# A change to a kernel

A Trainium2 kernel in Tile. Each change is traced through the code before it is run; then its result is given, and at the end why.

## The inputs

The reference program's inputs, by name, type and shape:

~~~text
x: float32 [32, 256, 256]
ctx_1024: float32 [32, 256, 256]
L0_xattn_Wq: float32 [256, 256]
L0_xattn_Wk: float32 [256, 256]
L0_xattn_Wv: float32 [256, 256]
L1_xattn_norm1_w: float32 [256]
L1_xattn_norm1_b: float32 [256]
L1_xattn_norm2_w: float32 [256]
L1_xattn_norm2_b: float32 [256]
L1_xattn_norm3_w: float32 [256]
L1_xattn_norm3_b: float32 [256]
L1_xattn_gamma1: float32 [256]
L1_xattn_gamma2: float32 [256]
L1_xattn_fc1_w: float32 [4, 256]
L1_xattn_fc1_b: float32 [4]
L1_xattn_fc2_w: float32 [256, 4]
L1_xattn_fc2_b: float32 [256]
~~~

## The kernel

This version passes the check below.

~~~python
from contextlib import ExitStack
import concourse.bass as bass
import concourse.tile as tile
from concourse import mybir
from concourse._compat import with_exitstack
from concourse.masks import make_identity
F32 = mybir.dt.float32
I32 = mybir.dt.int32
AF = mybir.ActivationFunctionType
ALU = mybir.AluOpType
AX = mybir.AxisListType
PSUM = bass.MemoryType.PSUM
P = 128
D = 256
NC = D // P
NH = 16
DK = D // NH
FH = 4
EPS = 1e-5
QB = 4
SL = 32
@with_exitstack
def tile_xattn_seq(
    ctx: ExitStack,
    tc: tile.TileContext,
    x: bass.AP,
    mem: bass.AP,
    wq: bass.AP,
    wk_w: bass.AP,
    wv: bass.AP,
    n1w: bass.AP,
    n1b: bass.AP,
    n2w: bass.AP,
    n2b: bass.AP,
    n3w: bass.AP,
    n3b: bass.AP,
    g1: bass.AP,
    g2: bass.AP,
    fc1w: bass.AP,
    fc1b: bass.AP,
    fc2w: bass.AP,
    fc2b: bass.AP,
    out: bass.AP,
):
    nc = tc.nc
    B = x.shape[0]
    NQ = B // QB
    NT = B * NC
    TQ = QB * NC
    NM, NK = FH + 1, FH + 2
    ctx.enter_context(tc.manual_schedule())
    const = ctx.enter_context(tc.tile_pool(name="const", bufs=1))
    small = ctx.enter_context(tc.tile_pool(name="small", bufs=3))
    ps = ctx.enter_context(tc.tile_pool(name="ps", bufs=2, space=PSUM))
    l0_stage, l0_psum, ps1_stage = (ExitStack() for _ in range(3))
    wk = ctx.enter_context(tc.tile_pool(name="work", bufs=2, side="right"))
    ld = ctx.enter_context(tc.tile_pool(name="ld", bufs=4, side="right"))
    l0 = l0_stage.enter_context(tc.tile_pool(name="l0", bufs=1))
    ps0 = l0_psum.enter_context(tc.tile_pool(name="ps0", bufs=1, space=PSUM))
    def bank(tag, name):
        return ps.tile([P, NC, D], F32, tag=tag, name=name)
    x_all = const.tile([P, B, NC, D], F32)
    skip = x_all.rearrange("p b t d -> p (b t) d")
    cq_of = {}
    def by_tokens(src):
        return src.rearrange("b (p t) d -> p b t d", t=NC)
    def load_c(q, first=0, queue=nc.sync):
        if q not in cq_of:
            cq_of[q] = ld.tile([P, QB, NC, D], F32, tag="cq", name=f"cq_{q}")
        n = 1 if first else QB
        lo = q * QB + (1 if first == 2 else 0)
        hi = q * QB + (1 if first == 1 else QB)
        queue.dma_start(cq_of[q][:, lo - q * QB : hi - q * QB], by_tokens(mem[lo:hi]))
    def load_x(lo, hi):
        nc.sync.dma_start(x_all[:, lo:hi], by_tokens(x[lo:hi]))
    load_x(0, 1)
    load_c(0, 1)
    w_nat = {}
    for name, w in (("q", wq), ("k", wk_w), ("v", wv)):
        w_nat[name] = wk.tile([P, NC, D], F32, tag="e", name=f"w{name}_nat", bufs=4)
        nc.scalar.dma_start(w_nat[name], w.rearrange("(c p) d -> p c d", p=P))
    vec = l0.tile([4 * NC, P], F32)
    def load_vec(i, v):
        nc.sync.dma_start(vec[NC * i : NC * (i + 1), :], v.rearrange("(c p) -> c p", p=P))
    load_vec(0, n1w)
    load_c(0, 2)
    for i, v in enumerate((n1b, n2w, n2b)):
        load_vec(i + 1, v)
    fc1_nat = l0.tile([FH, D], F32)
    nc.sync.dma_start(fc1_nat, fc1w)
    fc2_nat = l0.tile([P, NC, FH], F32)
    nc.sync.dma_start(fc2_nat, fc2w.rearrange("(c p) h -> p c h", p=P))
    m5 = const.tile([NM, D], F32)
    nc.sync.dma_start(m5[FH:NM, :], fc2b.unsqueeze(0))
    load_c(1)
    def rows(name, v, n):
        t = (l0 if name == "w3r" else const).tile([n, D], F32, name=name)
        nc.sync.dma_start(t, v.partition_broadcast(n))
        return t
    w3r = rows("w3r", n3w, NM)
    k6 = const.tile([NK, D], F32)
    nc.sync.dma_start(k6[NM:NK, :], n3b.unsqueeze(0))
    fc1b_bc = l0.tile([P, FH], F32)
    nc.sync.dma_start(fc1b_bc, fc1b.partition_broadcast(P))
    g1r, g2r = rows("g1r", g1, NM), rows("g2r", g2, NM)
    load_c(2)
    w2_bc = const.tile([P, D], F32)
    nc.sync.dma_start(w2_bc, n2w.partition_broadcast(P))
    tail = const.tile([NM, D], F32)
    nc.gpsimd.memset(tail, 0.0)
    nc.sync.dma_start(tail[FH:NM, :], n3b.unsqueeze(0))
    bias2 = const.tile([NM, D], F32)
    nc.gpsimd.memset(bias2, 0.0)
    nc.sync.dma_start(bias2[FH:NM, :], n2b.unsqueeze(0))
    load_x(1, 2 * QB)
    load_c(3)
    for q in range(2, NQ):
        load_x(q * QB, (q + 1) * QB)
    zeros = l0.tile([P, D], F32)
    nc.vector.memset(zeros, 0.0)
    idle = bank("et", "p_idle")
    for i in range(4):
        nc.tensor.matmul(idle[:, i % NC, :], zeros[:, 0:P], zeros, start=True, stop=True)
    ident = const.tile([P, P], F32)
    make_identity(nc, ident)
    wqT = l0.tile([P, NC, D], F32)
    wkT = l0.tile([P, NC, D], F32)
    wvT = l0.tile([P, NC, D], F32)
    v1 = l0.tile([P, NC, NH, SL], F32)
    nc.gpsimd.memset(v1, 0.0)
    nc.gpsimd.memset(v1[:, :, :, DK : DK + 1], 1.0)
    ones = l0.tile([P, P], F32)
    nc.gpsimd.memset(ones, 1.0)
    qT = l0.tile([P, QB, D], F32)
    kT = l0.tile([P, QB, D], F32)
    qmT = l0.tile([P, 2, D], F32)
    m_all = l0.tile([P, 2, NC, QB, SL], F32)
    nc.gpsimd.memset(m_all, 0.0)
    row_of = l0.tile([P, SL], F32)
    nc.vector.tensor_reduce(row_of, ident.rearrange("p (h c) -> p c h", c=SL), AX.X, ALU.add)
    half_of = l0.tile([P, 2], F32)
    nc.vector.tensor_reduce(
        half_of, row_of.rearrange("p (e c) -> p e c", c=DK), AX.X, ALU.add
    )
    q_half = l0.tile([P, 2], F32)
    nc.vector.tensor_scalar_mul(q_half, half_of, DK**-0.5)
    ones_at = DK, 0
    att = const.tile([P, NC, D], F32)
    g_sl = const.tile([P, 2, NC, QB, SL], F32)
    n_all = const.tile([P, NQ, NC, QB, NM], F32)
    fc1T = const.tile([P, NC, SL], F32)
    nc.gpsimd.memset(fc1T, 0.0)
    nc.gpsimd.memset(g_sl, 0.0)
    nc.gpsimd.memset(g_sl[:, :, :, :, FH:NM], 1.0)
    def turned(src, tag, name, psum=None):
        pt = psum(f"pt_{name}") if psum else bank(tag, f"pt_{name}")
        for dc in range(NC):
            for t in range(NC):
                nc.tensor.transpose(
                    pt[:, dc, t * P : (t + 1) * P], src[:, t, dc * P : (dc + 1) * P], ident
                )
        return pt
    def statistics(st, src):
        for t in range(NC):
            nc.vector.bn_stats(st[:, t, :], src[:, t, :])
    def moments(st, n, name, eng=None):
        eng = eng or nc.gpsimd
        def t(what, c=1, bufs=2):
            return small.tile([P, n, c], F32, tag=f"{what}{n}", name=f"{what}_{name}", bufs=bufs)
        sm, df, sq, v4, ve, nm = t("sm", 2), t("df"), t("sq"), t("v4"), t("ve"), t("nmean")
        rs, nmr = t("rs", 1, 3), t("nmr", 1, 3)
        eng.tensor_sub(df, st[:, :, 1:2], st[:, :, 4:5])
        eng.tensor_add(sm, st[:, :, 1:3], st[:, :, 4:6])
        eng.tensor_mul(sq, df, df)
        eng.tensor_scalar(v4, sm[:, :, 1:2], 4.0 / D, 4 * EPS, ALU.mult, ALU.add)
        eng.tensor_add(ve, v4, sq)
        nc.gpsimd.tensor_tensor(
            rs.rearrange("p n o -> p (n o)"),
            ve.rearrange("p n o -> p (n o)"),
            neg_half[:, 0:n],
            ALU.pow,
        )
        def product():
            eng.tensor_scalar(nm, sm[:, :, 0:1], -0.5, 0.0, ALU.mult, ALU.add)
            eng.tensor_mul(nmr, nm, rs)
        if eng is nc.gpsimd:
            product()
            return rs, nmr
        return rs, nmr, product
    neg_half = const.tile([P, 2 * TQ], F32)
    nc.gpsimd.memset(neg_half, -0.5)
    st_of, mc_of, mx_of = {}, {}, {}
    def st_tile(q):
        if q not in st_of:
            st_of[q] = small.tile([P, 2, QB, NC, 6], F32, tag="st", name=f"st_{q}", bufs=5)
        return st_of[q]
    def stats_c(n):
        q, b = n // QB, n % QB
        statistics(st_tile(q - 1)[:, 0, b], cq_of[q][:, b])
    def stats_x(n):
        q, b = n // QB, n % QB
        statistics(st_tile(q)[:, 1, b], x_all[:, n])
    def flat(st):
        return st.rearrange("p b t c -> p (b t) c")
    def moments_c(q):
        rn = moments(flat(st_of[q - 1][:, 0]), TQ, f"c{q}")
        for b in range(QB):
            mc_of[q * QB + b] = *rn, b * NC
    def moments_ahead(q):
        rs, nmr, product = moments(flat(st_of[q - 1][:, 0]), TQ, f"c{q}", nc.vector)
        for b in range(QB):
            mc_of[q * QB + b] = rs, nmr, b * NC
        return product
    def moments_x(q, lo, hi):
        rn = moments(flat(st_of[q][:, 1, lo:hi]), (hi - lo) * NC, f"x{q}_{lo}")
        for b in range(lo, hi):
            mx_of[q * QB + b] = *rn, (b - lo) * NC
    def first_moments(lo, hi):
        q, a, b = lo // QB, lo % QB, (hi - 1) % QB + 1
        rs, nmr, product = moments(
            flat(st_of[q][:, 1, a:b]), (hi - lo) * NC, f"x{q}_{a}", nc.vector
        )
        def ends():
            product()
            for n in range(lo, hi):
                mx_of[n] = rs, nmr, (n - lo) * NC
                norm_x(n)
        return ends
    def moments_both(q):
        rn = moments(st_of[q].rearrange("p k b t c -> p (k b t) c"), 2 * TQ, f"b{q}")
        for b in range(QB):
            mc_of[(q + 1) * QB + b] = *rn, b * NC
            mx_of[q * QB + b] = *rn, TQ + b * NC
    def norm_c(n):
        rs, nmr, i = mc_of.pop(n)
        for t in range(NC):
            row = cq_of[n // QB][:, n % QB, t, :]
            nc.gpsimd.tensor_scalar(
                row, row, rs[:, i + t, :], nmr[:, i + t, :], ALU.mult, ALU.add
            )
    def even_normed(*ns):
        for n in ns:
            rs, nmr, i = mc_of[n]
            row = cq_of[n // QB][:, n % QB, 0, :]
            nc.gpsimd.tensor_scalar(row, row, rs[:, i, :], nmr[:, i, :], ALU.mult, ALU.add)
    def odd_normed(*ns):
        for n in ns:
            rs, nmr, i = mc_of[n]
            row = cq_of[n // QB][:, n % QB, 1, :]
            nc.scalar.activation(
                row, row, AF.Identity, bias=nmr[:, i + 1, :], scale=rs[:, i + 1, :]
            )
    def norm_x(n):
        rs, nmr, i = mx_of.pop(n)
        row = x_all[:, n, 0, :]
        nc.gpsimd.tensor_scalar(row, row, rs[:, i, :], nmr[:, i, :], ALU.mult, ALU.add)
        row = x_all[:, n, 1, :]
        nc.scalar.activation(
            row, row, AF.Identity, bias=nmr[:, i + 1, :], scale=rs[:, i + 1, :]
        )
    nxT_of, nfT_of, col_of, eT_of, e_of = {}, {}, {}, {}, {}
    def turn_c(n, copy=nc.vector.tensor_copy, psum=None):
        q, b = n // QB, n % QB
        if b == 0:
            nxT_of[q] = wk.tile([P, QB, NC, D], F32, tag="nxT", name=f"nxT_{q}", bufs=2)
        copy(nxT_of[q][:, b], turned(cq_of[q][:, b], "tp", f"c_{n}", psum))
    def by_columns(psum, name, weights, moving, copy=nc.vector.tensor_copy):
        pg = psum(f"p{name}")
        for kc in range(NC):
            for b in range(QB):
                nc.tensor.matmul(
                    pg[SL * b : SL * (b + 1), 0, :],
                    weights(kc, b),
                    moving[:, b, kc, :],
                    start=(kc == 0),
                    stop=(kc == NC - 1),
                )
        t = wk.tile([P, D], F32, tag="col", name=f"col_{name}", bufs=3)
        copy(t, pg[:, 0, :])
        return t
    def tokens_first(psum, src, name):
        pt = psum(f"pt_{name}")
        for t in range(NC):
            nc.tensor.transpose(pt[:, 0, t * P : (t + 1) * P], src[:, t * P : (t + 1) * P], ident)
        return pt[:, 0, :].rearrange("p (t b c) -> p t b c", t=NC, c=SL)
    x0T = wk.tile([P, NC, D], F32, tag="nfT", name="x0T", bufs=3)
    c0T = wk.tile([P, NC, D], F32, tag="nfT", name="c0T", bufs=3)
    nc.vector.tensor_copy(x0T, turned(x_all[:, 0], "tp", "x0"))
    nc.scalar.copy(wqT, turned(w_nat["q"], "tp", "wq"))
    nc.vector.tensor_copy(c0T, turned(cq_of[0][:, 0], "et", "c0"))
    nc.scalar.copy(wkT, turned(w_nat["k"], "et", "wk"))
    def project(what, wt, src, k):
        pp = bank("tp", f"pp_{what}{k}")
        for dc in range(NC):
            nc.tensor.matmul(
                pp[:, 0, :],
                wt[:, dc, P * k : P * (k + 1)],
                src[:, dc, :],
                start=(dc == 0),
                stop=(dc == NC - 1),
            )
        return pp[:, 0, :]
    def project_queries(k, by_scalar):
        pp = project("q", wqT, x0T, k)
        for e in range(2):
            dst = qT[:, 2 * k + e, :]
            if by_scalar:
                nc.scalar.activation(
                    dst, pp, AF.Identity, bias=zeros[:, 0:1], scale=q_half[:, e : e + 1]
                )
            else:
                nc.vector.tensor_scalar(
                    dst, pp, half_of[:, e : e + 1], DK**-0.5, ALU.mult, ALU.mult
                )
    def project_keys(k):
        pp = project("k", wkT, c0T, k)
        for e in range(2):
            at = ones_at[e]
            nc.scalar.activation(
                kT[:, 2 * k + e, :],
                pp,
                AF.Identity,
                bias=row_of[:, at : at + 1],
                scale=half_of[:, e : e + 1],
            )
    def turn_values():
        nc.scalar.copy(wvT, turned(w_nat["v"], "tp", "wv"))
    def project_values(t, copy):
        pp = bank("tp", f"pp_v{t}")
        for dc in range(NC):
            nc.tensor.matmul(
                pp[:, t, :],
                c0T[:, dc, t * P : (t + 1) * P],
                wvT[:, dc, :],
                start=(dc == 0),
                stop=(dc == NC - 1),
            )
        copy(v1[:, t, :, 0:DK], pp[:, t, :].rearrange("p (h e) -> p h e", e=DK))
    def pair_products(*pairs):
        for t in range(NC):
            for p, lhs, rhs, dst in pairs:
                for i in range(2):
                    r = SL * (p % 2 * 2 + i)
                    nc.tensor.matmul(
                        dst[i][:, t, :],
                        lhs[r : r + SL, t * P : (t + 1) * P],
                        rhs[r : r + SL, :],
                        start=True,
                        stop=True,
                    )
    head_banks = [0]
    def four_banks(name):
        at = head_banks[0]
        head_banks[0] = (at + QB) % 6
        return [
            ps0.tile([P, NC, D], F32, tag=f"h{i}", name=f"{name}_{i}")
            if i < QB
            else bank("et", f"{name}_{i}")
            for i in ((at + n) % 6 for n in range(QB))
        ]
    spare = [0]
    def free_bank(name):
        spare[0] += 1
        i = 2 + spare[0] % 2
        return ps0.tile([P, NC, D], F32, tag=f"h{i}", name=name)
    def head_of(j, i):
        return 8 * (j // 2) + 2 * i + j % 2
    def head_queries(j):
        sq = four_banks(f"sq{j}")
        qk = qT[:, j, :], kT[:, j, :]
        pair_products((0, *qk, sq[0:2]), (1, *qk, sq[2:4]))
        return sq
    def head_maxima(j, sq, heads):
        for i in heads:
            nc.vector.tensor_reduce(
                m_all[:, j % 2, :, i, ones_at[j % 2]], sq[i], AX.X, ALU.max, negate=True
            )
    def head_less(j):
        pm = bank("tp", f"pm_{j}")
        for t in range(NC):
            nc.tensor.transpose(
                pm[:, 0, t * P : (t + 1) * P],
                m_all[:, j % 2, t].rearrange("p b c -> p (b c)"),
                ident,
            )
        return lambda: nc.vector.tensor_add(qmT[:, j % 2, :], pm[:, 0, :], qT[:, j, :])
    def head_keys(j):
        sk = four_banks(f"sk{j}")
        kq = kT[:, j, :], qmT[:, j % 2, :]
        pair_products((0, *kq, sk[0:2]), (1, *kq, sk[2:4]))
        eT_of[j] = wk.tile([P, QB, NC, D], F32, tag="eTq", name=f"eT_h{j}", bufs=2)
        for i in range(QB):
            nc.scalar.activation(eT_of[j][:, i], sk[i], AF.Exp)
    def tp_bank(name):
        return bank("tp", name)
    def head_values(j, copy=nc.scalar.copy):
        col_of[j] = by_columns(
            tp_bank,
            f"h{j}",
            lambda kt, i: v1[:, kt, head_of(j, i), :],
            eT_of.pop(j),
            copy,
        )
    def head_turned(j):
        pa = tokens_first(tp_bank, col_of.pop(j), f"h{j}")
        def weighted():
            rd = small.tile([P, NC, QB, 1], F32, tag="rdh", name=f"rd_h{j}")
            nc.vector.reciprocal(rd, pa[:, :, :, DK : DK + 1])
            nc.vector.tensor_mul(
                att.rearrange("p t (k i e d) -> p t k i e d", i=QB, e=2, d=DK)[
                    :, :, j // 2, :, j % 2, :
                ],
                pa[:, :, :, 0:DK],
                rd.to_broadcast([P, NC, QB, DK]),
            )
        return weighted
    vecT = l0.tile([P, 4 * NC], F32)
    f1T = l0.tile([P, NC * FH], F32)
    wq2 = const.tile([P, NC], F32)
    bq = const.tile([P, NC], F32)
    fc1b_all = const.tile([P, FH], F32)
    b1f = l0.tile([P, NC, FH], F32)
    att_scale = D**-0.5
    w1c, b1c, w2c, b2c = (vecT[:, NC * i : NC * (i + 1)] for i in range(4))
    def setup_fc1():
        pt = bank("tp", "pt_vec")
        nc.tensor.transpose(pt[:, 0, 0 : 4 * NC], vec, ident[0 : 4 * NC, 0 : 4 * NC])
        for dc in range(NC):
            nc.tensor.transpose(
                pt[:, 1, dc * FH : (dc + 1) * FH],
                fc1_nat[:, dc * P : (dc + 1) * P],
                ident[0:FH, 0:FH],
            )
        nc.scalar.copy(vecT, pt[:, 0, 0 : 4 * NC])
        nc.scalar.copy(f1T, pt[:, 1, 0 : NC * FH])
        for dc in range(NC):
            pf = f1T[:, dc * FH : (dc + 1) * FH]
            for dst, v, factor in ((fc1T[:, dc, 0:FH], w1c, 2.0), (b1f[:, dc, :], b1c, 1.0)):
                nc.gpsimd.tensor_scalar(
                    dst, pf, v[:, dc : dc + 1], factor, ALU.mult, ALU.mult
                )
    def setup_queries():
        w1s = l0.tile([P, NC], F32)
        nc.gpsimd.tensor_scalar(w1s, w1c, 2 * att_scale, 0.0, ALU.mult, ALU.add)
        nc.gpsimd.tensor_mul(bq, b2c, w1s)
        nc.gpsimd.tensor_mul(wq2, w2c, w1s)
        nc.gpsimd.tensor_scalar(wq2, wq2, 2.0, 0.0, ALU.mult, ALU.add)
        nc.gpsimd.tensor_scalar(w2_bc, w2_bc, 2.0, 0.0, ALU.mult, ALU.add)
    def setup_bias():
        pb = bank("tp", "p_b1f")
        for dc in range(NC):
            nc.tensor.matmul(
                pb[:, 0, 0:FH], ones, b1f[:, dc, :], start=(dc == 0), stop=(dc == NC - 1)
            )
        nc.vector.tensor_add(fc1b_all, pb[:, 0, 0:FH], fc1b_bc)
    m5c = l0.tile([NM, D], F32)
    m5_sum = l0.tile([NM, 1], F32)
    m5_nmean = l0.tile([NM, 1], F32)
    def setup_m():
        pt = bank("tp", "pt_m5")
        for dc in range(NC):
            nc.tensor.transpose(pt[0:FH, 0, dc * P : (dc + 1) * P], fc2_nat[:, dc, :], ident)
        nc.scalar.copy(m5[0:FH, :], pt[0:FH, 0, :])
    def setup_rows():
        nc.vector.tensor_reduce(m5_sum, m5, AX.X, ALU.add)
        nc.gpsimd.tensor_scalar(m5_nmean, m5_sum, -1.0 / D, 0.0, ALU.mult, ALU.add)
        nc.gpsimd.tensor_scalar(m5c, m5, m5_nmean, 0.0, ALU.add, ALU.add)
        nc.gpsimd.tensor_mul(k6[0:NM, :], m5c, w3r)
    mkT = l0.tile([P, NC, NM + NK], F32)
    outer = l0.tile([P, NC, NM * NM + NK * NK], F32)
    gram_m = const.tile([P, 1, NM, NM], F32)
    gram_k = const.tile([P, 1, NK, NK], F32)
    def setup_outer():
        pt = bank("tp", "pt_mk")
        for dc in range(NC):
            for src, n, at in ((m5c, NM, 0), (k6, NK, NM)):
                nc.tensor.transpose(
                    pt[:, dc, at : at + n], src[:, dc * P : (dc + 1) * P], ident[0:n, 0:n]
                )
        nc.vector.tensor_copy(mkT, pt[:, :, 0 : NM + NK])
        for dc in range(NC):
            for n, at, to in ((NM, 0, 0), (NK, NM, NM * NM)):
                v = mkT[:, dc, at : at + n]
                nc.gpsimd.tensor_mul(
                    outer[:, dc, to : to + n * n].rearrange("p (i j) -> p i j", j=n),
                    v.unsqueeze(2).to_broadcast([P, n, n]),
                    v.unsqueeze(1).to_broadcast([P, n, n]),
                )
    def setup_gram():
        pg = free_bank("p_gram")
        for dc in range(NC):
            nc.tensor.matmul(
                pg[:, 0, 0 : NM * NM + NK * NK],
                ones,
                outer[:, dc, :],
                start=(dc == 0),
                stop=(dc == NC - 1),
            )
        nc.vector.tensor_scalar_mul(
            gram_m.rearrange("p o i j -> p (o i j)"), pg[:, 0, 0 : NM * NM], 1.0 / D
        )
        nc.vector.tensor_scalar_mul(
            gram_k.rearrange("p o i j -> p (o i j)"),
            pg[:, 0, NM * NM : NM * NM + NK * NK],
            att_scale,
        )
    w_out = const.tile([P, D], F32)
    nc.gpsimd.memset(w_out, 0.0)
    def output_gammas():
        nc.vector.tensor_mul(g1r, g1r, g2r)
        nc.vector.tensor_mul(g2r, g2r, m5)
    def output_bias():
        nc.vector.tensor_mul(tail, tail, g1r)
        nc.vector.tensor_add(g2r, g2r, tail)
    def output_rows():
        nc.vector.tensor_add(g2r, g2r, bias2)
        nc.vector.tensor_mul(g1r, g1r, k6[0:NM, :])
        for j in range(QB):
            nc.sync.dma_start(w_out[SL * j : SL * j + NM, :], g2r)
            nc.sync.dma_start(w_out[SL * j + NM : SL * j + 2 * NM, :], g1r)
    on_scalar = nc.scalar.copy
    by_vector = nc.vector.tensor_copy
    def stats(*ns):
        for n in ns:
            stats_c(n)
    project_queries(0, False)
    project_keys(0)
    turn_values()
    stats(0, 1)
    sq = head_queries(0)
    head_maxima(0, sq, range(QB))
    setup_m()
    project_keys(1)
    project_queries(1, True)
    setup_rows()
    sq = head_queries(1)
    less = head_less(0)
    head_maxima(1, sq, (0,))
    less()
    head_maxima(1, sq, (1, 2, 3))
    setup_fc1()
    project_values(0, on_scalar)
    head_keys(0)
    setup_queries()
    stats(2)
    head_less(1)()
    setup_outer()
    stats(3)
    project_values(1, by_vector)
    moments_c(0)
    even_normed(0, 1, 2, 3)
    sq = head_queries(2)
    stats(4)
    head_maxima(2, sq, (0, 1))
    head_values(0)
    setup_bias()
    head_maxima(2, sq, (2, 3))
    head_keys(1)
    odd_normed(0, 1)
    weighted = head_turned(0)
    stats(5)
    head_less(2)()
    weighted()
    sq = head_queries(3)
    stats(6)
    head_maxima(3, sq, range(QB))
    head_values(1)
    odd_normed(2, 3)
    head_keys(2)
    weighted = head_turned(1)
    stats(7)
    moments_c(1)
    even_normed(4, 5, 6, 7)
    head_less(3)()
    weighted()
    setup_gram()
    head_keys(3)
    stats(8, 9)
    head_values(2, by_vector)
    turn_c(0, by_vector, free_bank)
    turn_c(1, by_vector, free_bank)
    weighted = head_turned(2)
    stats(10)
    weighted()
    odd_normed(4, 5)
    head_values(3)
    turn_c(2, on_scalar, free_bank)
    odd_normed(6, 7)
    stats(11)
    c_ends = moments_ahead(2)
    head_turned(3)()
    turn_c(3, on_scalar, free_bank)
    load_c(4)
    turn_c(4, on_scalar)
    turn_c(5, on_scalar)
    l0_psum.close()
    ps1 = ps1_stage.enter_context(
        tc.tile_pool(name="ps1", bufs=2, space=PSUM, reuse_waits="tile")
    )
    def sm_bank(name):
        return ps1.tile([P, NC, D], F32, tag="sm", name=name)
    def add_attention(lo, hi):
        nc.gpsimd.dma_start(
            x_all[:, lo:hi],
            att.unsqueeze(1).to_broadcast([P, hi - lo, NC, D]),
            accum_op=ALU.add,
        )
    def turn_x(n):
        px = turned(x_all[:, n], "tp", f"x_{n}")
        nfT_of[n] = wk.tile([P, NC, D], F32, tag="nfT", name=f"nfT_{n}", bufs=3)
        for dc in range(NC):
            nc.scalar.activation(
                nfT_of[n][:, dc, :],
                px[:, dc, :],
                AF.Identity,
                bias=bq[:, dc : dc + 1],
                scale=wq2[:, dc : dc + 1],
            )
    def scale_skip(n):
        nc.gpsimd.tensor_mul(
            x_all[:, n], x_all[:, n], w2_bc.unsqueeze(1).to_broadcast([P, NC, D])
        )
    def cross_scores(n):
        nxT, nfT = nxT_of[n // QB][:, n % QB], nfT_of.pop(n)
        sc = ps1.tile([P, NC, D], F32, tag="s", name=f"sc_{n}")
        for qt in range(NC):
            for dc in range(NC):
                nc.tensor.matmul(
                    sc[:, qt, :],
                    nfT[:, dc, qt * P : (qt + 1) * P],
                    nxT[:, dc, :],
                    start=(dc == 0),
                    stop=(dc == NC - 1),
                )
        def softmax():
            nm = small.tile([P, NC], F32, tag="nm", name=f"nm_{n}")
            nc.vector.tensor_reduce(nm, sc, AX.X, ALU.max, negate=True)
            e = wk.tile([P, NC, D], F32, tag="e", name=f"e_{n}", bufs=4)
            for qt in range(NC):
                nc.scalar.activation(e[:, qt, :], sc[:, qt, :], AF.Exp, bias=nm[:, qt : qt + 1])
            e_of[n] = e
        return softmax
    def cross_turned(n):
        q, b = n // QB, n % QB
        if b == 0:
            eT_of[q] = wk.tile([P, QB, NC, D], F32, tag="eTq", name=f"eTq_{q}", bufs=2)
        nc.scalar.copy(eT_of[q][:, b], turned(e_of.pop(n), "et", f"e_{n}"))
    def values(q):
        col_of[q] = by_columns(
            sm_bank,
            f"f{q}",
            lambda kc, b: fc1T[:, kc, :],
            nxT_of[q],
            nc.scalar.copy if q < 2 else nc.vector.tensor_copy,
        )
    def values_turned(q):
        g = tokens_first(sm_bank, col_of.pop(q), f"f{q}")
        nc.vector.tensor_copy(g_sl[:, q % 2, :, :, 0:FH], g[:, :, :, 0:FH])
    def cross_values(q):
        col_of[q] = by_columns(
            sm_bank if q < NQ - 1 else tp_bank, f"v{q}", lambda kc, b: g_sl[:, q % 2, kc, b, :], eT_of.pop(q)
        )
    def cross_weighted(q):
        g = tokens_first(sm_bank if q < NQ - 1 else tp_bank, col_of.pop(q), f"v{q}")
        nc.vector.tensor_copy(n_all[:, q], g[:, :, :, 0:NM])
    def add_first(n):
        nc.vector.tensor_add(x_all[:, n], x_all[:, n], att)
        stats_x(n)
    add_attention(QB, 2 * QB)
    add_first(0)
    ends = first_moments(0, 1)
    turn_c(6, by_vector)
    values(0)
    turn_c(7, on_scalar)
    c_ends()
    load_c(5)
    add_first(1)
    ends()
    values_turned(0)
    values(1)
    turn_x(0)
    odd_normed(8, 9)
    ends = first_moments(1, 2)
    add_attention(2 * QB, 3 * QB)
    add_first(2)
    ends()
    values_turned(1)
    even_normed(8, 9)
    ends = first_moments(2, 3)
    l0_stage.close()
    late = ctx.enter_context(tc.tile_pool(name="late", bufs=1, reuse_waits="tile"))
    v_sl = late.tile([P, NQ, NC, QB, SL], F32)
    u_sl = late.tile([P, NQ, NC, QB, SL], F32)
    t_sl = late.tile([P, NQ, NC, QB, SL], F32)
    HQ = NQ // 2
    zeroed = [
        *((sl[:, k * HQ : (k + 1) * HQ], 0.0) for sl in (v_sl, u_sl, t_sl) for k in range(2)),
        (v_sl[:, :, :, :, FH:NM], 1.0),
        (u_sl[:, :, :, :, NM : NK + 1], 1.0),
    ]
    scaled_at = [25, 26, 26, 27, 27, 28, 29, 29, 31, 31, 32, 32, 32, 32]
    def first_step(s, between=()):
        q, b = s // QB, s % QB
        if b == 0 and 2 <= q and q + 4 < NQ:
            load_c(q + 4)
        if s in (2, 3):
            add_attention((s + 1) * QB, (s + 2) * QB)
        elif b == 0 and 0 < q < NQ - 4:
            add_attention((q + 4) * QB, (q + 5) * QB)
        late_turn = s in (27, 29, 31)
        if 0 <= s - 2 < B and not late_turn:
            cross_turned(s - 2)
        if s < QB:
            stats_c(s + 3 * QB)
        if 2 <= s < 2 * QB:
            for n in (2 * s, 2 * s + 1):
                stats_x(n)
            if s < QB:
                ends = first_moments(2 * s, 2 * s + 2)
        if QB <= s and s + 3 * QB < B:
            stats_c(s + 3 * QB)
        if s >= 2 * QB and s + 2 * QB < B:
            stats_x(s + 2 * QB)
        if b == QB - 1 and 4 <= q + 2 < NQ:
            if q + 3 < NQ:
                moments_both(q + 2)
            else:
                moments_x(q + 2, 0, QB)
        if QB < s < B - 1:
            turn_x(s + 1)
        for n in {9: (12,), 10: (13, 14), 11: (15,)}.get(s, ()):
            norm_x(n)
        if 3 * QB <= s < B - 2 * QB:
            norm_x(s + QB)
        elif B - 2 * QB < s <= B - QB:
            norm_x(s + QB - 1)
        if s + QB < B and s >= QB:
            turn_c(s + QB)
        for n in {7: (13,), 8: (14, 15), 9: (16, 17), 10: (18,)}.get(s, ()):
            norm_c(n)
        if 2 * QB + 2 < s < B - 2 * QB:
            norm_c(s + 2 * QB)
        for n, at in enumerate(scaled_at):
            if s == at:
                scale_skip(n)
        if 2 * QB <= s < 2 * QB + len(zeroed):
            nc.gpsimd.memset(*zeroed[s - 2 * QB])
        if b == 2 and 1 < q < NQ:
            values_turned(q)
        if b == 1 and 1 < q < NQ:
            values(q)
        if b == 2 and 0 < q <= NQ:
            cross_values(q - 1)
        if b == 3 and 0 < q <= NQ:
            cross_weighted(q - 1)
        for f, *args in between:
            f(*args)
        if s < B:
            softmax = cross_scores(s)
            if s <= QB:
                turn_x(s + 1)
            if s == 0:
                add_first(3)
            softmax()
        if late_turn:
            cross_turned(s - 2)
        if s in (1, 2):
            even_normed(s + 2 * QB + 1)
            odd_normed(s + 2 * QB + 1)
        if s in (2, 3):
            ends()
        elif s == QB:
            moments_x(2, 0, 2)
        elif s == QB + 1:
            norm_x(2 * QB)
            moments_x(2, 2, QB)
        elif s == QB + 2:
            norm_x(2 * QB + 1)
            moments_c(3)
            norm_x(2 * QB + 2)
            norm_c(3 * QB)
        elif s == QB + 3:
            norm_x(2 * QB + 3)
        elif s == 2 * QB:
            moments_both(3)
    n_flat = n_all.rearrange("p g t b c -> p (g t b) c")
    v_flat = v_sl.rearrange("p g t b c -> p (g t b) c")
    u_flat = u_sl.rearrange("p g t b c -> p (g t b) c")
    t_flat = t_sl.rearrange("p g t b c -> p (g t b) c")
    def hidden(lo, hi):
        ts, n = slice(lo * TQ, hi * TQ), (hi - lo) * TQ
        rd = small.tile([P, n, 1], F32, tag=f"rdf{n}", name=f"rd_f{lo}", bufs=1)
        nc.vector.reciprocal(rd, n_flat[:, ts, FH:NM])
        pre = small.tile([P, n, FH], F32, tag=f"pre{n}", name=f"pre_{lo}", bufs=1)
        nc.vector.tensor_mul(pre, n_flat[:, ts, 0:FH], rd.to_broadcast([P, n, FH]))
        pre2 = small.tile([P, n, FH], F32, tag=f"pre2{n}", name=f"pre2_{lo}", bufs=1)
        nc.vector.tensor_add(pre2, pre, fc1b_all.unsqueeze(1).to_broadcast([P, n, FH]))
        return lambda: nc.scalar.activation(v_flat[:, ts, 0:FH], pre2, AF.Gelu)
    TG = 2 * TQ
    def rows_of(k):
        ts = slice(k * TG, (k + 1) * TG)
        return v_flat[:, ts, 0:NM], u_flat[:, ts, 0:NK], t_flat[:, ts, 0:NK]
    third = {}
    def times_gram(src, gram, n, name):
        w = late.tile([P, TG, n, n], F32, tag=f"w{n}", name=f"w_{name}", bufs=1)
        nc.gpsimd.tensor_mul(
            w, src.unsqueeze(2).to_broadcast([P, TG, n, n]), gram.to_broadcast([P, TG, n, n])
        )
        return w
    def third_a(k):
        third[k] = times_gram(rows_of(k)[0], gram_m, NM, f"m{k}")
    def third_b(k):
        vg = small.tile([P, TG, NM], F32, tag="vg3", name=f"vg3_{k}", bufs=2)
        nc.vector.tensor_reduce(vg, third.pop(k), AX.X, ALU.add)
        vgv = small.tile([P, TG, NM], F32, tag="vgv3", name=f"vgv3_{k}", bufs=2)
        nc.gpsimd.tensor_mul(vgv, vg, rows_of(k)[0])
        third[k] = vgv
    def third_c(k):
        v5, u6, _ = rows_of(k)
        var = small.tile([P, TG], F32, tag="var3", name=f"var3_{k}", bufs=2)
        nc.vector.tensor_reduce(var, third.pop(k), AX.X, ALU.add)
        ve = small.tile([P, TG], F32, tag="ve3", name=f"ve3_{k}", bufs=2)
        nc.gpsimd.tensor_scalar(ve, var, 0.0, EPS, ALU.max, ALU.add)
        r3 = small.tile([P, TG, 1], F32, tag="r3", name=f"r3_{k}", bufs=2)
        nc.gpsimd.tensor_tensor(
            r3.rearrange("p t o -> p (t o)"), ve, neg_half[:, 0:TG], ALU.pow
        )
        nc.gpsimd.tensor_mul(u6[:, :, 0:NM], v5, r3.to_broadcast([P, TG, NM]))
        third[k] = times_gram(u6, gram_k, NK, f"k{k}")
    def third_d(k):
        nc.vector.tensor_reduce(rows_of(k)[2], third.pop(k), AX.X, ALU.add)
    ut_of, vt_of, pvt_of = {}, {}, {}
    def slots_first(dst, sl):
        for t in range(NC):
            nc.tensor.transpose(
                dst[:, t * P : (t + 1) * P], sl[:, t, :, :].rearrange("p b c -> p (b c)"), ident
            )
    def turn_u(g, copy=nc.scalar.copy):
        pt = bank("tp", f"pt_u{g}")
        slots_first(pt[:, 0, :], u_sl[:, g])
        slots_first(pt[:, 1, :], t_sl[:, g])
        ut_of[g] = late.tile([P, NC, D], F32, tag="ut", name=f"ut_{g}", bufs=3)
        copy(ut_of[g], pt)
    def turn(what, sl, g, copy=nc.scalar.copy):
        pt = bank("tp", f"pt_{what}{g}")
        slots_first(pt[:, 0, :], sl[:, g])
        vt_of[what, g] = late.tile([P, D], F32, tag=f"{what}t", name=f"{what}t_{g}", bufs=2)
        copy(vt_of[what, g], pt[:, 0, :])
    def turn_v(g, copy=nc.scalar.copy):
        turn("v", v_sl, g, copy)
    def turn_t(g, copy=nc.scalar.copy):
        turn("t", t_sl, g, copy)
    def by_queries(p, dst):
        ut = ut_of[p // 2]
        return p, ut[:, 1, :], ut[:, 0, :], dst
    def by_keys(p, dst):
        return p, ut_of[p // 2][:, 0, :], vt_of["t", p // 2], dst
    def to_output(p, dst):
        return p, vt_of["v", p // 2], w_out, dst
    def self_values(g):
        pvt_of[g] = by_columns(
            tp_bank, f"u{g}", lambda kt, b: u_sl[:, g, kt, b, :], eT_of.pop(NQ + g), nc.scalar.copy
        )
    def self_weighted(g):
        pvt = pvt_of.pop(g)
        pt = bank("tp", f"pt_a{g}")
        for t in range(NC):
            nc.tensor.transpose(pt[:, 0, t * P : (t + 1) * P], pvt[:, t * P : (t + 1) * P], ident)
        return pt[:, 0, :].rearrange("p (n c) -> p n c", c=SL)
    def divide(g, pa):
        rd = small.tile([P, TQ, 1], F32, tag="rd2", name=f"rd2_{g}")
        nc.vector.reciprocal(rd, pa[:, :, NM : NM + 1])
        nc.vector.tensor_mul(
            v_flat[:, g * TQ : (g + 1) * TQ, NM : 2 * NM],
            pa[:, :, 0:NM],
            rd.to_broadcast([P, TQ, NM]),
        )
    def two_banks(name):
        return [sm_bank(f"{name}_{i}") for i in range(2)]
    def early_scores(g):
        first = [bank("et", f"sc0_{2 * g}_{i}") for i in range(2)]
        second = two_banks(f"sc0_{2 * g + 1}")
        pair_products(by_queries(2 * g, first), by_queries(2 * g + 1, second))
        for b, sc in enumerate(first + second):
            nc.vector.tensor_reduce(t_sl[:, g, :, b, NK], sc, AX.X, ALU.max, negate=True)
    def early_weights(g):
        first = [bank("et", f"sc1_{2 * g}_{i}") for i in range(2)]
        second = two_banks(f"sc1_{2 * g + 1}")
        pair_products(by_keys(2 * g, first), by_keys(2 * g + 1, second))
        eT_of[NQ + g] = ld.tile([P, QB, NC, D], F32, tag="cq", name=f"eT2_{g}")
        for b, sc in enumerate(first + second):
            nc.scalar.activation(eT_of[NQ + g][:, b], sc, AF.Exp)
    gelu_of = {}
    def hide(lo, hi):
        gelu_of[lo] = hidden(lo, hi)
    def activate(lo):
        gelu_of.pop(lo)()
    between = {
        20: [(hide, 0, 4)],
        24: [(output_gammas,)],
        25: [(output_bias,)],
        27: [(output_rows,)],
        28: [(turn_t, 0, by_vector), (hide, 4, 6)],
        29: [(early_weights, 0)],
        30: [(turn_t, 1, by_vector)],
        31: [(self_values, 0)],
    }
    beside = {
        20: [(activate, 0), (third_a, 0)],
        21: [(third_b, 0), (third_a, 1)],
        22: [(third_c, 0), (third_b, 1)],
        24: [(third_d, 0), (third_c, 1)],
        25: [(turn_u, 0, by_vector)],
        26: [(turn_u, 1, by_vector), (early_scores, 0), (third_d, 1)],
        28: [(activate, 4), (third_a, 2), (early_scores, 1)],
        29: [(third_b, 2), (turn_u, 2, by_vector)],
        30: [(third_c, 2), (early_scores, 2)],
        31: [(turn_u, 3, by_vector), (third_d, 2)],
    }
    for s in range(B):
        first_step(s, between.get(s, ()))
        if s < 2:
            ends()
            if s == 0:
                ends = first_moments(3, 4)
        for f, *args in beside.get(s, ()):
            f(*args)
    ps1_stage.close()
    ps2 = ctx.enter_context(tc.tile_pool(name="ps2", bufs=1, space=PSUM, reuse_waits="tile"))
    def pair_bank(tag, name):
        t = ps2.tile([P, 2, NC, D], F32, tag=tag, name=name)
        return t, [t[:, i] for i in range(2)]
    def scores_max(p, sc):
        b = p % 2 * 2
        nc.vector.tensor_reduce(
            t_sl[:, p // 2, :, b : b + 2, NK].rearrange("p t b -> p b t"),
            sc,
            AX.X,
            ALU.max,
            negate=True,
        )
    def weights(p, sc):
        if p % 2 == 0:
            eT_of[NQ + p // 2] = ld.tile([P, QB, NC, D], F32, tag="cq", name=f"eT2_{p // 2}")
        b = p % 2 * 2
        nc.scalar.activation(eT_of[NQ + p // 2][:, b : b + 2], sc, AF.Exp)
    def out_banks(p):
        return [bank("et", f"po_{p}_{i}") for i in range(2)]
    def output(p, po):
        if isinstance(po, list):
            for i in range(2):
                n = 2 * p + i
                nc.vector.tensor_add(x_all[:, n], po[i], x_all[:, n])
        else:
            xs = x_all[:, 2 * p : 2 * p + 2]
            nc.vector.tensor_add(xs, po, xs)
        nc.sync.dma_start(by_tokens(out[2 * p : 2 * p + 2]), x_all[:, 2 * p : 2 * p + 2])
    first_step(B)
    first_step(B + 1)
    sc, banks = pair_bank("s1", "sc1_2")
    pair_products(by_keys(2, banks))
    weights(2, sc)
    first_step(B + 2)
    pa = self_weighted(0)
    divide(0, pa)
    for j in range(3, NQ):
        turn_t(j - 1)
        if j == 3:
            turn_v(0, by_vector)
        sc0, b0 = pair_bank("s0", f"sc0_{2 * j}")
        sc1, b1 = pair_bank("s1", f"sc1_{2 * j - 3}")
        pair_products(by_queries(2 * j, b0), by_keys(2 * j - 3, b1))
        scores_max(2 * j, sc0)
        if j > 3:
            turn_v(j - 3)
        weights(2 * j - 3, sc1)
        if j == 3:
            first_step(B + 3)
            hide(6, 8)
            activate(6)
            third_a(3)
        if j + 1 < NQ:
            turn_u(j + 1)
        po = out_banks(2 * j - 6)
        sc0, b0 = pair_bank("s0", f"sc0_{2 * j + 1}")
        pair_products(to_output(2 * j - 6, po), by_queries(2 * j + 1, b0))
        if j < NQ - 1:
            output(2 * j - 6, po)
            scores_max(2 * j + 1, sc0)
        else:
            scores_max(2 * j + 1, sc0)
            output(2 * j - 6, po)
        self_values(j - 2)
        if j == NQ - 1:
            break
        if j == 3:
            third_b(3)
        if j == 4:
            third_d(3)
        sc1, b1 = pair_bank("s1", f"sc1_{2 * j - 2}")
        po = out_banks(2 * j - 5)
        pair_products(by_keys(2 * j - 2, b1), to_output(2 * j - 5, po))
        weights(2 * j - 2, sc1)
        pa = self_weighted(j - 2)
        output(2 * j - 5, po)
        divide(j - 2, pa)
        if j == 3:
            third_c(3)
        done = len(scaled_at) + max(3 * (j - 3), 4 * (j - 3) - 2)
        for n in range(done, min(done + (3 if j < 5 else 4), B)):
            scale_skip(n)
    for n in range(len(scaled_at) + 14, B):
        scale_skip(n)
    g = NQ - 1
    sc1, b1 = pair_bank("s1", f"sc1_{2 * g - 2}")
    pair_products(by_keys(2 * g - 2, b1))
    weights(2 * g - 2, sc1)
    turn_t(g)
    sc0, b0 = pair_bank("s0", f"sc1_{2 * g - 1}")
    pair_products(by_keys(2 * g - 1, b0))
    pa = self_weighted(g - 2)
    weights(2 * g - 1, sc0)
    divide(g - 2, pa)
    sc1, b1 = pair_bank("s1", f"sc1_{2 * g}")
    po = out_banks(2 * g - 5)
    pair_products(by_keys(2 * g, b1), to_output(2 * g - 5, po))
    output(2 * g - 5, po)
    turn_v(g - 2)
    weights(2 * g, sc1)
    self_values(g - 1)
    sc0, b0 = pair_bank("s0", f"sc1_{2 * g + 1}")
    po = out_banks(2 * g - 4)
    pair_products(by_keys(2 * g + 1, b0), to_output(2 * g - 4, po))
    weights(2 * g + 1, sc0)
    pa = self_weighted(g - 1)
    divide(g - 1, pa)
    output(2 * g - 4, po)
    po1, b1 = pair_bank("s1", f"po_{2 * g - 3}")
    pair_products(to_output(2 * g - 3, b1))
    turn_v(g - 1)
    output(2 * g - 3, po1)
    self_values(g)
    po = out_banks(2 * g - 2)
    po1, b1 = pair_bank("s0", f"po_{2 * g - 1}")
    pair_products(to_output(2 * g - 2, po), to_output(2 * g - 1, b1))
    pa = self_weighted(g)
    divide(g, pa)
    output(2 * g - 2, po)
    turn_v(g)
    output(2 * g - 1, po1)
    po = out_banks(2 * g)
    po1, b1 = pair_bank("s1", f"po_{2 * g + 1}")
    pair_products(to_output(2 * g, po), to_output(2 * g + 1, b1))
    output(2 * g, po)
    output(2 * g + 1, po1)
_INS = [
    "x",
    "ctx_1024",
    "L0_xattn_Wq",
    "L0_xattn_Wk",
    "L0_xattn_Wv",
    "L1_xattn_norm1_w",
    "L1_xattn_norm1_b",
    "L1_xattn_norm2_w",
    "L1_xattn_norm2_b",
    "L1_xattn_norm3_w",
    "L1_xattn_norm3_b",
    "L1_xattn_gamma1",
    "L1_xattn_gamma2",
    "L1_xattn_fc1_w",
    "L1_xattn_fc1_b",
    "L1_xattn_fc2_w",
    "L1_xattn_fc2_b",
]
_OUTS = [((32, 256, 256), "float32")]
def kernel(**inputs):
    import numpy as _np
    import concourse.bacc as _bacc
    import concourse.tile as _tile
    from concourse import mybir as _mybir
    from concourse.bass_utils import run_bass_kernel_spmd as _run
    nc = _bacc.Bacc("TRN2", target_bir_lowering=False, num_devices=1)
    arrays, args = {}, []
    for name in _INS:
        a = _np.ascontiguousarray(inputs[name])
        arrays[f"in_{name}_dram"] = a
        args.append(
            nc.dram_tensor(
                f"in_{name}_dram", a.shape, _mybir.dt.from_np(a.dtype), kind="ExternalInput"
            ).ap()
        )
    for i, (shape, dtype) in enumerate(_OUTS):
        dt = _mybir.dt.from_np(_np.dtype(dtype))
        args.append(nc.dram_tensor(f"out_{i}_dram", shape, dt, kind="ExternalOutput").ap())
    with _tile.TileContext(nc) as tc:
        tile_xattn_seq(tc, *args)
    r = _run(nc, [arrays], core_ids=[0])
    got = tuple(r.results[0][f"out_{i}_dram"] for i in range(len(_OUTS)))
    return got[0]
~~~

## The check

Each version is built for the chip and then run in the instruction-level simulator with its race detector on. The run must end, and the outputs must be finite and agree with the reference within bounds. A version can fail by a data race, a semaphore race, a deadlock, NaN or inf, wrong values, a read of memory that it has not written, or a refusal by the build. The simulator fills memory that was never written with NaN and refuses most reads of bytes that still belong to an earlier tile. Tile gives a tile its slot at its first write; tiles of one tag take their slots in the order in which the code first writes them, while other ready work may be reordered; a deadlock over slots is found when the kernel is built.

## Change 1, to the kernel above

~~~diff
--- before.py
+++ after.py
@@ -114,7 +114,7 @@
     nc.sync.dma_start(bias2[FH:NM, :], n2b.unsqueeze(0))
     load_x(1, 2 * QB)
     load_c(3)
-    for q in range(2, NQ):
+    for q in range(2, NQ - 2):
         load_x(q * QB, (q + 1) * QB)
     zeros = l0.tile([P, D], F32)
     nc.vector.memset(zeros, 0.0)
@@ -263,7 +263,10 @@
         q, b = n // QB, n % QB
         if b == 0:
             nxT_of[q] = wk.tile([P, QB, NC, D], F32, tag="nxT", name=f"nxT_{q}", bufs=2)
-        copy(nxT_of[q][:, b], turned(cq_of[q][:, b], "tp", f"c_{n}", psum))
+        pt = turned(cq_of[q][:, b], "tp", f"c_{n}", psum)
+        if copy is None:
+            return lambda: nc.vector.tensor_copy(nxT_of[q][:, b], pt)
+        copy(nxT_of[q][:, b], pt)
     def by_columns(psum, name, weights, moving, copy=nc.vector.tensor_copy):
         pg = psum(f"p{name}")
         for kc in range(NC):
@@ -358,10 +361,9 @@
             else bank("et", f"{name}_{i}")
             for i in ((at + n) % 6 for n in range(QB))
         ]
-    spare = [0]
+    spare = [3, 2, 3, 0, 1, 2, 3]
     def free_bank(name):
-        spare[0] += 1
-        i = 2 + spare[0] % 2
+        i = spare.pop(0)
         return ps0.tile([P, NC, D], F32, tag=f"h{i}", name=name)
     def head_of(j, i):
         return 8 * (j // 2) + 2 * i + j % 2
@@ -477,7 +479,7 @@
                 nc.tensor.transpose(
                     pt[:, dc, at : at + n], src[:, dc * P : (dc + 1) * P], ident[0:n, 0:n]
                 )
-        nc.vector.tensor_copy(mkT, pt[:, :, 0 : NM + NK])
+        nc.scalar.copy(mkT, pt[:, :, 0 : NM + NK])
         for dc in range(NC):
             for n, at, to in ((NM, 0, 0), (NK, NM, NM * NM)):
                 v = mkT[:, dc, at : at + n]
@@ -496,13 +498,10 @@
                 start=(dc == 0),
                 stop=(dc == NC - 1),
             )
-        nc.vector.tensor_scalar_mul(
-            gram_m.rearrange("p o i j -> p (o i j)"), pg[:, 0, 0 : NM * NM], 1.0 / D
-        )
-        nc.vector.tensor_scalar_mul(
-            gram_k.rearrange("p o i j -> p (o i j)"),
-            pg[:, 0, NM * NM : NM * NM + NK * NK],
-            att_scale,
+        nm = NM * NM
+        nc.scalar.mul(gram_m.rearrange("p o i j -> p (o i j)"), pg[:, 0, 0:nm], 1.0 / D)
+        nc.scalar.mul(
+            gram_k.rearrange("p o i j -> p (o i j)"), pg[:, 0, nm : nm + NK * NK], att_scale
         )
     w_out = const.tile([P, D], F32)
     nc.gpsimd.memset(w_out, 0.0)
@@ -546,7 +545,7 @@
     head_less(1)()
     setup_outer()
     stats(3)
-    project_values(1, by_vector)
+    project_values(1, on_scalar)
     moments_c(0)
     even_normed(0, 1, 2, 3)
     sq = head_queries(2)
@@ -573,26 +572,27 @@
     even_normed(4, 5, 6, 7)
     head_less(3)()
     weighted()
-    setup_gram()
     head_keys(3)
     stats(8, 9)
-    head_values(2, by_vector)
+    head_values(2)
+    setup_gram()
+    stats(10)
     turn_c(0, by_vector, free_bank)
-    turn_c(1, by_vector, free_bank)
+    odd_normed(4)
+    head_values(3)
+    odd_normed(5)
+    stats(11)
     weighted = head_turned(2)
-    stats(10)
     weighted()
-    odd_normed(4, 5)
-    head_values(3)
+    turn_c(1, on_scalar, free_bank)
+    weighted = head_turned(3)
+    weighted()
     turn_c(2, on_scalar, free_bank)
-    odd_normed(6, 7)
-    stats(11)
-    c_ends = moments_ahead(2)
-    head_turned(3)()
     turn_c(3, on_scalar, free_bank)
     load_c(4)
-    turn_c(4, on_scalar)
-    turn_c(5, on_scalar)
+    odd_normed(6, 7)
+    turned_4 = turn_c(4, None, free_bank)
+    turn_c(5, on_scalar, free_bank)
     l0_psum.close()
     ps1 = ps1_stage.enter_context(
         tc.tile_pool(name="ps1", bufs=2, space=PSUM, reuse_waits="tile")
@@ -669,18 +669,20 @@
     add_attention(QB, 2 * QB)
     add_first(0)
     ends = first_moments(0, 1)
+    turned_4()
     turn_c(6, by_vector)
     values(0)
     turn_c(7, on_scalar)
-    c_ends()
     load_c(5)
+    ends()
+    c_ends = moments_ahead(2)
     add_first(1)
-    ends()
     values_turned(0)
     values(1)
     turn_x(0)
+    ends = first_moments(1, 2)
+    c_ends()
     odd_normed(8, 9)
-    ends = first_moments(1, 2)
     add_attention(2 * QB, 3 * QB)
     add_first(2)
     ends()
@@ -703,14 +705,16 @@
         q, b = s // QB, s % QB
         if b == 0 and 2 <= q and q + 4 < NQ:
             load_c(q + 4)
-        if s in (2, 3):
-            add_attention((s + 1) * QB, (s + 2) * QB)
-        elif b == 0 and 0 < q < NQ - 4:
-            add_attention((q + 4) * QB, (q + 5) * QB)
+            if q == 2:
+                load_x((NQ - 2) * QB, B)
+        if s in (2, QB):
+            add_attention((s // 2 + 2) * QB, (s // 2 + 3) * QB)
+        elif b == 0 and 1 < q < NQ - 3:
+            add_attention((q + 3) * QB, (q + 4) * QB)
         late_turn = s in (27, 29, 31)
         if 0 <= s - 2 < B and not late_turn:
             cross_turned(s - 2)
-        if s < QB:
+        if s < 2:
             stats_c(s + 3 * QB)
         if 2 <= s < 2 * QB:
             for n in (2 * s, 2 * s + 1):
@@ -735,7 +739,7 @@
         elif B - 2 * QB < s <= B - QB:
             norm_x(s + QB - 1)
         if s + QB < B and s >= QB:
-            turn_c(s + QB)
+            turn_c(s + QB, on_scalar if s < QB + 2 else by_vector)
         for n in {7: (13,), 8: (14, 15), 9: (16, 17), 10: (18,)}.get(s, ()):
             norm_c(n)
         if 2 * QB + 2 < s < B - 2 * QB:
@@ -764,6 +768,8 @@
             softmax()
         if late_turn:
             cross_turned(s - 2)
+        if s in (2, 3):
+            stats_c(s + 3 * QB)
         if s in (1, 2):
             even_normed(s + 2 * QB + 1)
             odd_normed(s + 2 * QB + 1)
~~~

### Trace

**Step 1. The diff, hunk by hunk.**
- Preamble `load_x` loop: now `range(2, NQ - 2)`, so x_all[8:24].
- `turn_c`: the transposes are split from the copy; `copy=None` returns a lambda that copies `pt` to nxT on VectorE.
- `free_bank`: list `[3, 2, 3, 0, 1, 2, 3]` over ps0 tags h0..h3.
- `setup_outer`, `setup_gram`, `project_values(1)`: PSUM reads move to ScalarE.
- Layer-0 tail: reordered, `turned_4` held, `moments_ahead(2)` removed here.
- After ps1 opens: `turned_4()`, `ends()`, `moments_ahead(2)` and `c_ends()` placed anew.
- `first_step`: load of x[24:32] at s=8; `add_attention` schedule; `stats_c(14)`, `stats_c(15)` later; `turn_c(8)`, `turn_c(9)` copied by ScalarE.

**Step 2. Are x_all[24:32] loaded before use?** At s=8, b=0 and q=2, and q+4=6<8, so `load_c(6)` then `load_x(24, 32)` run. The new `add_attention` calls are: s=2 gives 12:16; s=4 gives 16:20; q=2 (s=8) gives 20:24; q=3 (s=12) gives 24:28; q=4 (s=16) gives 28:32. With 4:8 and 8:12 before the loop and 0..3 by `add_first`, each image gets it exactly once. The first reads by `stats_x(s + 2*QB)` are 16 at s=8, 20 at s=12, 24 at s=16, 28 at s=20. Each follows its addition by four steps and the load comes earlier still. A DMA that updates bytes written by another DMA needs the first one's semaphore, by the Trainium skill's page on DMA; both name overlapping slices of x_all, so the tracked dependence supplies it.

**Step 3. Can the SP queue stall at s=8?** `load_c(6)` takes the slot of cq_2 (four slots; cq_4 took cq_0's, cq_5 took cq_1's). The last readers of cq_2 are the transposes of `turn_c(11)` at s=7. They precede it, so `load_x` behind it proceeds.

**Step 4. Bank list.** Calls in order: gram 3, c_0 2, c_1 3, c_2 0, c_3 1, c_4 2, c_5 3. That is seven pops for seven entries. `four_banks` starts run 0,4,2,0,4,2,0,4: sk2 holds h0..h3, sk3 holds et, et, h0, h1. Gram in h3 waits for sk2_3's Exp, c_0 in h2 for sk2_2's, c_2 and c_3 for sk3's. Those Exps are written before on ScalarE. c_1 waits for the gram's two `nc.scalar.mul`, c_4 for c_0's vector copy, c_5 for c_1's scalar copy. All those readers come earlier in the code, so no slot cycle arises.

**Step 5. New engine operands.** `nc.scalar.copy(mkT, pt[:, :, 0:11])` and the two `mul` calls read PSUM as F32 and write SBUF, which ScalarE may do. Counts match: 25 and 36 columns. The factors 1/D and att_scale stay. The local `nm` shadows nothing used there. `v1[:, 1, :, 0:DK]` is written before `head_values(0)`.

**Step 6. Data order in the tail.** `turn_c(4)` needs both rows of image 4: `even_normed(4..7)` and `odd_normed(4)` precede it. `turn_c(5)` follows `odd_normed(5)`; `turn_c(6)` and `turn_c(7)` follow `odd_normed(6, 7)`. `head_turned(3)` and its `weighted()` finish att before any `add_attention`. Column tiles (three slots): h3 reuses h0's, read by `head_turned(0)`; f0 reuses h1's. eT_h3 reuses eT_h1's slot after `head_values(1)`. The tp tag holds no pending bank across two later uses.

**Step 7. Held copy `turned_4`.** Its tile pt_c_4 lies in ps0 tag h2, and `l0_psum.close()` comes before the copy. Can a ps1 tile overwrite it first? ps1 needs four banks and ps holds the other four, so h2's bank is reused. The first ps1 write is `values(0)`, later in the code than `turned_4()`. Tile's release of a tile depends on all its accessors and is generated after tracing, and `reuse_waits="tile"` asks for waits per tile. So the copy should be among the accessors that are waited for. The builder's code for a read after the pool has closed is not printed; this stays a residual risk.

**Step 8. Would the order hold even without that wait?** If tags take banks in order, sm gets h0 and h1, and s gets h2 and h3. The first write of s is `cross_scores(0)`. It needs nfT_0, from `turn_x(0)`, from `norm_x(0)`, from `product()` on VectorE inside `ends()`, which follows `turned_4()` on VectorE. The chain passes through the copy's engine after the copy. Under that layout the write is ordered anyway; the layout itself is not shown.

**Step 9. Is nxT_1 complete?** `turn_c(4)` makes the tile, `turn_c(5)` writes part 1 first, `turned_4()` part 0, then 6 and 7. `values(1)` reads all four after that. The lambda binds q=1, b=0 and pt of its own call.

**Step 10. Moments.** `ends()` for image 0 runs before `moments_ahead(2)`, whose input st_1 holds stats 8 to 11, all done. It sets `mc_of[8..11]`; nmr is written in `c_ends()`, and `odd_normed(8, 9)` is the first reader, on the line after. `even_normed(8, 9)` follows. The n=2 tags: (0,1) is finished before `first_moments(1, 2)`, and that before (2,3). rs8 has three slots for c0, c1, c2, and all fit.

**Step 11. Moved `stats_c` and scalar `turn_c`.** Stats 14 and 15 now end s=2 and s=3; their reader `moments_c(3)` is at s=6. The tile st_2 was first written by `stats_c(12)` at s=0. `turn_c(8)` at s=4 takes nxT_0's slot, whose readers `values(0)` and `cross_scores(0..3)` all precede it. The ScalarE copy waits on TensorE work that needs nothing later from ScalarE. No cycle there.

**Step 12. Weighing.** No certain fault appears. The riskiest access is the read of pt_c_4 after `l0_psum.close()`. The program order `turned_4()` before `values(0)`, with releases that wait for all accessors, closes it as far as the printed lines show. If it failed, a race or a refusal over a released tile would be the form. The forecast is a pass.

Verdict before the run: it passes the check (chance of passing: 70 in 100).

### Result

The version passed the check. It also gave the right result on a Trainium2 chip.

## Why change 1 passed

A near version read memory that it had not written, or went out of bounds:

~~~text
RuntimeError: Attempt to read data for sbuf tensor nmr_c2_676 (id: 113) accessed memory that's uninitialized
~~~

From that version to this one:

~~~diff
--- before.py
+++ after.py
@@ -681,7 +681,7 @@
     values(1)
     turn_x(0)
-    odd_normed(8, 9)
     ends = first_moments(1, 2)
     c_ends()
+    odd_normed(8, 9)
     add_attention(2 * QB, 3 * QB)
     add_first(2)
~~~

The place most easily broken is the deferred half of the moments. `moments_ahead(2)` computes the scale `rs` at once. The bias `nmr` is written only by `product()`, which `c_ends()` calls: `eng.tensor_mul(nmr, nm, rs)` on VectorE. `odd_normed(8, 9)` reads both on ScalarE through `bias=nmr[:, i + 1, :]`. Here `c_ends()` stands on the line before `odd_normed(8, 9)`, so the write is traced first and the read depends on it.

The near version differs only in having `odd_normed(8, 9)` before `c_ends()`. There the read of `nmr` is traced with no earlier write, so no read-after-write dependence can be built. The message names tensor `nmr_c2_676` as uninitialized. The name `nmr_c2` comes from `moments_ahead(2)`, and that read is the only one placed before its write, so the reader is very likely `odd_normed(8, 9)`; the message does not name the instruction.

The rule comes from the code and the message: dependences follow traced accesses, and a read traced before its write waits for nothing. `mc_of` gave no protection, since `moments_ahead` fills it before `nmr` is written. The kernel before the change ran `c_ends()` well ahead of `odd_normed(8, 9)`.

The trace in hindsight. Step 10 decided it: `nmr` is written in `c_ends()` and `odd_normed(8, 9)` reads it on the next line, which is exactly the line order the near version lacks. Recounts hold: seven pops for seven entries of `spare`, head bank starts 0, 4, 2, 0, 4, 2, 0, 4, and a gap of four steps from each `add_attention` to `stats_x` of images 16, 20, 24 and 28. Step 7 rested on builder code that is not printed, and step 8 on an assumed bank layout. The pass shows that the late `turned_4()` after `l0_psum.close()` is accepted and gives right values; it does not show which wait orders it. Step 12 ranked that copy above the `nmr` order, which was the more easily broken place.

To carry over. When a helper returns a closure that finishes part of its result, and calls around it are moved, check that the closure is called before every reader of the deferred tile. A dictionary entry that already holds the tile proves nothing about its bytes.
